# Small GpSimd memsets interleaved with the row gathers of the edge phase and the output phase

A Trainium2 kernel in raw Bass, reviewed for correctness before it was run.

## The reference

~~~python
import numpy as np
import jax
import jax.numpy as jnp
def _softmax(x, axis=-1):
    return jax.nn.softmax(x, axis=axis)
def _gelu(x):
    return jax.nn.gelu(x, approximate=True)
def _silu(x):
    return jax.nn.silu(x)
def _sigmoid(x):
    return jax.nn.sigmoid(x)
def _layernorm(x, axis=-1, eps=1e-05):
    m = jnp.mean(x, axis=axis, keepdims=True)
    v = jnp.var(x, axis=axis, keepdims=True)
    return (x - m) / jnp.sqrt(v + eps)
def _scatter_add(tgt, idx, src, axis=0):
    return tgt.at[idx].add(src)
def _segment_sum(src, seg, n):
    return jax.ops.segment_sum(src, seg, n)
kernel_name = 'mk_gnn_resnorm_d2_gnn_r8_9f5202'
def setup_inputs(seed: int=0):
    np.random.seed(seed)
    _w = jnp.asarray
    def _rec_inputs():
        import jax
        import jax.numpy as jnp
        _gk = jax.random.key(seed)
        x = -0.0003713 + 1 * jax.random.normal(jax.random.fold_in(_gk, 1), (6250, 128), jnp.float32)
        src = jax.random.randint(jax.random.fold_in(_gk, 2), (200000,), 0, 6250, jnp.int32)
        dst = jnp.minimum((6250 * jax.random.uniform(jax.random.fold_in(_gk, 3), (200000,)) ** 2.0).astype(jnp.int32), 49999)
        _o = jnp.argsort(dst, stable=True)
        src = src[_o]
        dst = dst[_o]
        edge_attr_128 = jax.random.uniform(jax.random.fold_in(_gk, 12), (200000, 128), jnp.float32, 0.0, 1)
        edge_weight = jax.random.uniform(jax.random.fold_in(_gk, 13), (200000,), jnp.float32, 0.0, 4.99999)
        return (x, src, dst, edge_attr_128, edge_weight)
    x, src, dst, edge_attr_128, edge_weight = _rec_inputs()
    def _L0_gnn_setup():
        import jax, jax.numpy as jnp
        import numpy as np
        N_NODES = 12500
        N_RAND_EDGES = 200000
        D = 128
        def _graph_conv(x, W, b, src, dst, norm_src, norm_dst, n_nodes, act):
            h = x @ W
            m = h[src] * norm_src[:, None]
            agg = jax.ops.segment_sum(m, dst, num_segments=n_nodes)
            out = agg * norm_dst[:, None] + b
            return jax.nn.relu(out) if act else out
        key = jax.random.key(seed)
        k_feat, k_src, k_dst, k_w1, k_w2, k_w3 = jax.random.split(key, 6)
        feats = jax.random.normal(k_feat, (N_NODES, D), dtype=jnp.float32)
        src_r = jax.random.randint(k_src, (N_RAND_EDGES,), 0, N_NODES, dtype=jnp.int64)
        dst_r = jax.random.randint(k_dst, (N_RAND_EDGES,), 0, N_NODES, dtype=jnp.int64)
        loops = jnp.arange(N_NODES, dtype=jnp.int64)
        src = jnp.concatenate([src_r, loops])
        dst = jnp.concatenate([dst_r, loops])
        scale = 1.0 / np.sqrt(D)
        W1 = jax.random.normal(k_w1, (D, D), dtype=jnp.float32) * scale
        W2 = jax.random.normal(k_w2, (D, D), dtype=jnp.float32) * scale
        W3 = jax.random.normal(k_w3, (D, D), dtype=jnp.float32) * scale
        b1 = jnp.zeros((D,), dtype=jnp.float32)
        b2 = jnp.zeros((D,), dtype=jnp.float32)
        b3 = jnp.zeros((D,), dtype=jnp.float32)
        return {'feats': feats, 'W1': W1, 'b1': b1, 'W2': W2, 'b2': b2, 'W3': W3, 'b3': b3, 'src': src, 'dst': dst}
    _L0_gnn_all = _L0_gnn_setup()
    _L0_gnn_in = {k: v for k, v in _L0_gnn_all.items() if k in ('W1', 'b1', 'W2', 'b2', 'W3', 'b3')}
    del _L0_gnn_all
    def _L1_gnn_setup():
        import jax, jax.numpy as jnp
        import numpy as np
        IN_FEATS = 128
        OUT_FEATS = 128
        N_NODES = 2500
        N_EDGES = 80000
        R_MIN, R_MAX = (0.0, 5.0)
        LN2 = 0.6931471805599453
        def ssp(x):
            return jax.nn.softplus(x) - LN2
        key = jax.random.key(seed)
        ks = jax.random.split(key, 12)
        h = jax.random.normal(ks[0], (N_NODES, IN_FEATS), dtype=jnp.float32)
        edge_feat = jax.random.uniform(ks[1], (N_EDGES, IN_FEATS), dtype=jnp.float32)
        dist = jax.random.uniform(ks[2], (N_EDGES,), dtype=jnp.float32) * R_MAX
        src = jax.random.randint(ks[3], (N_EDGES,), 0, N_NODES)
        dst = jax.random.randint(ks[4], (N_EDGES,), 0, N_NODES)
        s = 0.1
        W1 = jax.random.normal(ks[5], (IN_FEATS, IN_FEATS), dtype=jnp.float32) * s
        b1 = jnp.zeros((IN_FEATS,), dtype=jnp.float32)
        W2 = jax.random.normal(ks[6], (IN_FEATS, IN_FEATS), dtype=jnp.float32) * s
        b2 = jnp.zeros((IN_FEATS,), dtype=jnp.float32)
        W3 = jax.random.normal(ks[7], (IN_FEATS, OUT_FEATS), dtype=jnp.float32) * s
        b3 = jnp.zeros((OUT_FEATS,), dtype=jnp.float32)
        return {'h': h, 'edge_feat': edge_feat, 'dist': dist, 'src': src, 'dst': dst, 'W1': W1, 'b1': b1, 'W2': W2, 'b2': b2, 'W3': W3, 'b3': b3}
    _L1_gnn_all = _L1_gnn_setup()
    _L1_gnn_in = {k: v for k, v in _L1_gnn_all.items() if k in ('W1', 'b1', 'W2', 'b2', 'W3', 'b3')}
    del _L1_gnn_all
    return {'x': x, 'src': src, 'dst': dst, 'edge_attr_128': edge_attr_128, 'edge_weight': edge_weight, 'L0_gnn_W1': _L0_gnn_in['W1'], 'L0_gnn_b1': _L0_gnn_in['b1'], 'L0_gnn_W2': _L0_gnn_in['W2'], 'L0_gnn_b2': _L0_gnn_in['b2'], 'L0_gnn_W3': _L0_gnn_in['W3'], 'L0_gnn_b3': _L0_gnn_in['b3'], 'L1_gnn_W1': _L1_gnn_in['W1'], 'L1_gnn_b1': _L1_gnn_in['b1'], 'L1_gnn_W2': _L1_gnn_in['W2'], 'L1_gnn_b2': _L1_gnn_in['b2'], 'L1_gnn_W3': _L1_gnn_in['W3'], 'L1_gnn_b3': _L1_gnn_in['b3']}
def reference(x, src, dst, edge_attr_128, edge_weight, L0_gnn_W1, L0_gnn_b1, L0_gnn_W2, L0_gnn_b2, L0_gnn_W3, L0_gnn_b3, L1_gnn_W1, L1_gnn_b1, L1_gnn_W2, L1_gnn_b2, L1_gnn_W3, L1_gnn_b3):
    import jax
    import jax.numpy as jnp
    def _L0_gnn_ref(feats, W1, b1, W2, b2, W3, b3, src, dst):
        import jax, jax.numpy as jnp
        import numpy as np
        N_NODES = 12500
        N_RAND_EDGES = 200000
        D = 128
        def _graph_conv(x, W, b, src, dst, norm_src, norm_dst, n_nodes, act):
            h = x @ W
            m = h[src] * norm_src[:, None]
            agg = jax.ops.segment_sum(m, dst, num_segments=n_nodes)
            out = agg * norm_dst[:, None] + b
            return jax.nn.relu(out) if act else out
        n = feats.shape[0]
        ones = jnp.ones(src.shape[0], dtype=feats.dtype)
        deg_out = jnp.clip(jax.ops.segment_sum(ones, src, num_segments=n), 1.0)
        deg_in = jnp.clip(jax.ops.segment_sum(ones, dst, num_segments=n), 1.0)
        norm_src = jax.lax.rsqrt(deg_out)[src]
        norm_dst = jax.lax.rsqrt(deg_in)
        h = _graph_conv(feats, W1, b1, src, dst, norm_src, norm_dst, n, act=True)
        h = _graph_conv(h, W2, b2, src, dst, norm_src, norm_dst, n, act=True)
        h = _graph_conv(h, W3, b3, src, dst, norm_src, norm_dst, n, act=False)
        return h
    def _L1_gnn_ref(h, edge_feat, dist, src, dst, W1, b1, W2, b2, W3, b3):
        import jax, jax.numpy as jnp
        import numpy as np
        IN_FEATS = 128
        OUT_FEATS = 128
        N_NODES = 2500
        N_EDGES = 80000
        R_MIN, R_MAX = (0.0, 5.0)
        LN2 = 0.6931471805599453
        def ssp(x):
            return jax.nn.softplus(x) - LN2
        n_nodes = h.shape[0]
        centers = jnp.linspace(R_MIN, R_MAX, IN_FEATS, dtype=jnp.float32)
        delta = (R_MAX - R_MIN) / (IN_FEATS - 1)
        coeff = -0.5 / (delta * delta)
        bf = jnp.exp(coeff * (dist[:, None] - centers[None, :]) ** 2)
        bf = ssp(bf @ W1 + b1)
        bf = ssp(bf @ W2 + b2)
        cut = jnp.where(dist < R_MAX, 0.5 * (jnp.cos(jnp.pi * dist / R_MAX) + 1.0), 0.0)
        msg = h[src] * edge_feat * bf * cut[:, None]
        agg = jax.ops.segment_prod(msg, dst, num_segments=n_nodes)
        out = ssp(agg @ W3 + b3)
        return out
    x = _layernorm(x + _L0_gnn_ref(x, L0_gnn_W1, L0_gnn_b1, L0_gnn_W2, L0_gnn_b2, L0_gnn_W3, L0_gnn_b3, src, dst), axis=-1)
    x = _layernorm(x + _L1_gnn_ref(x, edge_attr_128, edge_weight, src, dst, L1_gnn_W1, L1_gnn_b1, L1_gnn_W2, L1_gnn_b2, L1_gnn_W3, L1_gnn_b3), axis=-1)
    return x
_drawn_inputs = setup_inputs
def setup_inputs(seed=0):
    import zlib
    import numpy as np
    out = dict(_drawn_inputs(seed))
    spreads = {'L0_gnn_b1': (0.0, 0.277),
     'L0_gnn_b2': (0.0, 0.1),
     'L0_gnn_b3': (0.0, 0.1),
     'L1_gnn_b1': (0.0, 0.1),
     'L1_gnn_b2': (0.0, 0.1),
     'L1_gnn_b3': (0.0, 0.1)}
    factors = {'edge_weight': 8.0, 'L0_gnn_W1': 7.991}
    for name, (base, spread) in spreads.items():
        noise = np.random.default_rng([zlib.crc32(name.encode()), seed]).standard_normal(out[name].shape)
        drawn = base * np.exp(spread * noise) if base else spread * noise
        out[name] = jnp.asarray(drawn.astype(out[name].dtype))
    for name, factor in factors.items():
        out[name] = (out[name] * factor).astype(out[name].dtype)
    return out
~~~

## The kernel before

This version passed the check below.

Parts that the change does not touch are left out, as marked.

~~~python
import math
import numpy as np
import concourse.bass as bass
from concourse import mybir
from contextlib import ExitStack
F32 = mybir.dt.float32
BF16 = mybir.dt.bfloat16
F32R = mybir.dt.float32r
I32 = mybir.dt.int32
ALU = mybir.AluOpType
ACT = mybir.ActivationFunctionType
P = 128
N = 6250
E = 200000
D = 128
NT = -(-N // P)
NP = NT * P
CH = -(-E // P)
C4 = 4
BLK = P * C4
STREAMS = 8
SUPER = 4
PBLK = STREAMS * P
TS = SUPER * -(-E // (P * STREAMS * SUPER))
EPP = STREAMS * TS
EP = P * EPP
CT = -(-(EP // P) // P)
GS = 10
IS = 7 * GS
IH = NT * IS
SB = 490
BLOCKS = 16
S = BLOCKS * SB
ITS = S // IS
ST = -(-S // P)
SP_ = ST * P
PARTS = 2
NG7 = 7
RING = 7
WIDE = 2
NEAR = 4
NEARC = NEAR * IS
PADNODE = 8191
SRCBITS = 13
CUTOFF = 5.0
LN2 = 0.6931471805599453
SOFT_MAX = 18.0
EPS = 1e-5
DELTA = CUTOFF / (D - 1)
COEFF = -0.5 / (DELTA * DELTA)
KT = 2 * STREAMS
KW = TS // 2
KL = E - (P - 1) * EPP
SUPERS = TS // SUPER
HGRP = 4
groups = [(a, min(a + HGRP, NT)) for a in range(0, NT, HGRP)]
NG = len(groups)
assert 0 < KL < EPP and KL % SUPER == 0 and KT % 4 == 0 and TS % 2 == 0 and KW <= P
assert CH + N - 1 <= S and BLOCKS * SB == ITS * IS and NT == NG7 * NG7
def gnn(nc, x, src, dst, edge_attr, edge_weight, w1, b1, w2, b2, w3, b3, v1, c1, v2, c2, v3, c3, out):
    scratch = lambda name, shape, dt: nc.dram_tensor(name, shape, dt, kind="Internal").ap()
    wt_d = scratch("weight_by_step", (EP,), F32)
    pk_d = scratch("packed_edges", (EP,), I32)
    kn_d = scratch("keep_and_norm_of_steps", (2, SP_), F32)
    pair_d = scratch("edges_up_to_and_in_degree", (SP_, 2), F32)
    p_d = scratch("step_counts", (NG7, P, ITS, SB), BF16)
    h_d = scratch("h_rows", (S, D), F32)
    x1_d = scratch("x1_rows", (NP, D), F32)
    run_d = scratch("running_products", (EP + 1, D), F32)
    ONES_ROW = EP
    ef_most = bass.AP(edge_attr.tensor, 0, [[EPP * D, P - 1], [TS * D, STREAMS], [1, TS * D]])
    ef_last = bass.AP(edge_attr.tensor, (P - 1) * EPP * D, [[EPP * D, 1], [1, KL * D]])
    outer = ExitStack()
    with outer:
        sb_in = lambda stack: (lambda name, shape, dt=F32: stack.enter_context(nc.sbuf_tensor(name, shape, dt)))
        sb = sb_in(outer)
        sem = lambda name: outer.enter_context(nc.semaphore(name))
        prep_sems = []
        def psem(name):
            prep_sems.append(nc.alloc_semaphore(name=name))
            return prep_sems[-1]
        ident = sb("ident", [P, P])
        iota_f = sb("iota_f", [P, P])
        pcol = sb("pcol", [P, 1])
        edge_src = sb("edge_src", [P, STREAMS, TS], I32)
        edge_same = sb("edge_same", [P, STREAMS, TS])
        edge_first = sb("edge_first", [P, STREAMS, TS])
        last_row = sb("last_row", [P, NT], I32)
        last_i = sb("last_i", [P, NT], I32)
        norm_src = sb("norm_src", [P, NT])
        v1_sb, v2_sb = sb("v1_sb", [D, D]), sb("v2_sb", [D, D])
        c1_sb, c1_turned = sb("c1_sb", [D, 1]), sb("c1_turned", [D, 1])
        c1_less = sb("c1_less", [D, 1])
        c2_all = sb("c2_all", [P, BLK])
        fd_i = sb("fd_i", [P, CT], I32)
        part_same, part_new, part_one = (sb(n, [P, STREAMS]) for n in ("part_same", "part_new", "part_one"))
        e_row = sb("e_row", [P, STREAMS], I32)
        s_fd = psem("s_first_in")
        center, halves, soft_max = sb("center", [P, 1]), sb("halves", [P, 1]), sb("soft_max", [P, 1])
        psum = outer.enter_context(nc.psum_tensor("psum", [P, 8 * 512], F32))
        banks = [psum[:, 512 * i:512 * i + 512] for i in range(8)]
        x_sb = sb("x_sb", [P, NT, D])
        with ExitStack() as ph:
            sbt = sb_in(ph)
            pcol_i = sbt("pcol_i", [P, 1], I32)
            ones_row = sbt("ones_row", [1, D])
            e_next = sbt("e_next", [P, 1], I32)
            e_same = sbt("e_same", [P, EPP])
            half_pi = sbt("half_pi", [P, 1])
            first_new = sbt("first_new", [P, STREAMS])
            all_same, goes_on = sbt("all_same", [P, STREAMS]), sbt("goes_on", [P, STREAMS])
            at_row = sbt("at_row", [P, STREAMS])
            s_pads, s_iota, s_const = psem("s_pads"), psem("s_iota"), psem("s_const")
            s_dst, s_src, s_next, s_wt = psem("s_dst_in"), psem("s_src_in"), psem("s_next_in"), psem("s_wt_in")
            s_pk, s_prep, s_wtt, s_wtc = psem("s_packed"), psem("s_prep_stored"), psem("s_wt_turned"), psem("s_wt_copied")
            s_ang, s_sin = psem("s_ang"), psem("s_sin")
            src_k = edge_src[:].rearrange("p s t -> p (s t)")
            same_k = edge_same[:].rearrange("p s t -> p (s t)")
            first_k = edge_first[:].rearrange("p s t -> p (s t)")
            lo_hot = sbt("lo_hot", [P, 2, 7, P, GS], BF16)
            hi_hot = sbt("hi_hot", [P, 2, IS, NT + 1], BF16)
            rep_lo = sbt("rep_lo", [P, P, GS], BF16)
            rep_hi = sbt("rep_hi", [P, NT + 1], BF16)
            lo_t = sbt("lo_t", [P, SP_], BF16)
            hi_t = sbt("hi_t", [P, SP_, 2], BF16)
            stage = sbt("stage", [P, 2, NT, IS], BF16)
            RTILES = 9
            rows = sbt("rows", [P, 2, RTILES, P], I32)
            ints = sbt("ints", [P, 3, RTILES, P], I32)
            edge_d, lo_i, hi_i = ints[:, 0], ints[:, 1], ints[:, 2]
            mine = sbt("mine", [P, RTILES, P], BF16)
            lo_b = sbt("lo_b", [P, RTILES, P], BF16)
            hi_b = sbt("hi_b", [P, RTILES, P], BF16)
            ident_b = sbt("ident_b", [P, P], BF16)
            zero_b = sbt("zero_b", [P, P], BF16)
            ones_f = sbt("ones_f", [P, P])
            neg_tri = sbt("neg_tri", [P, P])
            strict = sbt("strict", [ST, ST])
            chunk_no = sbt("chunk_no", [P, CT], I32)
            fd_parts = sbt("fd_parts", [P, 4, CT], I32)
            fd_f = sbt("fd_f", [P, 4, CT])
            number = sbt("number", [P, ST])
            W2 = NT + ST
            marks = sbt("marks", [P, W2])
            before = sbt("before", [P, W2])
            upto = sbt("upto", [P, W2])
            chunk_i = sbt("chunk_i", [P, ST], I32)
            step_w = sbt("step_w", [P, ST])
            cnt = sbt("cnt", [P, ST])
            kc = sbt("kc", [ST, 2, P])
            zeros_r = sbt("zeros_r", [ST, P])
            seg_sum = sbt("seg_sum", [ST, P])
            kept = sbt("kept", [ST, P])
            row_sum = sbt("row_sum", [ST, P])
            tails = sbt("tails", [1, 2, ST])
            carry_r = sbt("carry_r", [1, ST + 1])
            carry_c = sbt("carry_c", [ST, 2])
            pair = sbt("pair", [ST, P, 2])
            norm_s = sbt("norm_s", [ST, P])
            RB = [-(-j * 16 * IS // P) for j in range(8)]
            assert RB[7] <= ST
            RB[7] = ST
            lo_all = lo_hot[:].rearrange("p r g i s -> p (r g i s)")
            hi_all = hi_hot[:].rearrange("p r s h -> p (r s h)")
            FIRSTS = CT * (2 * P + NT + ST) + 1
            lent = lambda tile, start, n, dt: tile[:, start + 2 * EPP * n:start + 2 * EPP * (n + 1)].bitcast(dt)
            assert FIRSTS % 2 == 0 and FIRSTS + 8 * EPP <= 14 * P * GS
            e_in, number_k, e_ang = (lent(lo_all, FIRSTS, n, F32) for n in range(3))
            iota_k = lent(lo_all, FIRSTS, 3, I32)
            e_dst, e_pk = (lent(hi_all, 0, n, I32) for n in range(2))
            assert RB[1] * P + 2 * EPP <= SP_ and RB[1] * P + KT * P <= SP_
            e_wt = lent(lo_t, RB[1] * P, 0, F32)
            wt_t = hi_t[:, RB[1] * P:(RB[1] + KT) * P, :].rearrange("p n a -> p (n a)").bitcast(F32).rearrange(
                "p (j k) -> p j k", k=P)
            iota_i = hi_all[:, 4 * EPP:4 * EPP + 2 * P].bitcast(I32)
            number_i = hi_all[:, 4 * EPP + 2 * P:4 * EPP + 2 * (P + ST)].bitcast(I32)
            flat = lo_all
            first_hots = []
            for n, at in ((P, 0), (NT, P), (P, P + NT), (ST, 2 * P + NT)):
                first_hots.append(flat[:, CT * at:CT * (at + n)].rearrange("p (c n) -> p c n", n=n))
            TBANKS = 3
            fills = []
            for j in range(7):
# ... lines 184 to 204 left out
            with nc.Block() as block:
                @block.sync
                def _(sp):
# ... lines 208 to 262 left out
                    for r in range(2):
                        sp.wait_ge(s_pst[r], 16 * (ITS // 2 + 1))
                @block.gpsimd
                def _(pool):
                    nc.gpsimd.memset(ones_row[:], 1.0)
                    nc.gpsimd.iota(iota_i, [[1, P]], base=0, channel_multiplier=0)
                    nc.gpsimd.iota(pcol_i[:], [[1, 1]], base=0, channel_multiplier=1)
                    nc.gpsimd.iota(chunk_no[:], [[P, CT]], base=0, channel_multiplier=1)
                    nc.gpsimd.iota(number_i, [[P, ST]], base=0, channel_multiplier=1).then_inc(s_num, 1)
                    nc.gpsimd.iota(iota_k, [[0, STREAMS], [1, TS]], base=0, channel_multiplier=0).then_inc(s_iota, 1)
                    pk_rows = pk_d.rearrange("(c e) -> c e", e=P)
                    pool.wait_ge(s_chunk, 1)
# ... lines 275 to 582 left out
        with ExitStack() as ph:
# ... lines 584 to 622 left out
            LATE = next(t for t in range(NT) if blocks_for(t) == BLOCKS)
            assert NT - 7 < LATE < NT
            PARTS_AT = {7: 0, 8: 1, 10: 2, 12: 3, 14: 4}
            assert all(blocks_for(7 * q + 6) <= b - 1 for b, q in PARTS_AT.items())
            X_AT = {5: 0, 6: 1, 7: 2, 8: 3, 10: 4, 12: 5, 14: 6}
            LEAD = [(0, g) for g in range(5)] + [(1, g) for g in range(5)] + [(0, 5), (0, 6), (1, 5), (1, 6)]
            FIRST_DONE = LEAD.index((0, 6)) + 1
# ... lines 630 to 649 left out
            NORMS = [(7 * q, 7 * q + 7) for q in range(6)] + [(42, LATE), (LATE, NT)]
            CUTS = (0, 35, LATE, NT)
            NORMS_TO = (5, 7, 8)
            STORES = [(7 * q, 7 * q + 7) for q in range(5)] + [(35, LATE), (LATE, NT)]
# ... lines 654 to 658 left out
            with nc.Block() as block:
                @block.sync
                def _(sp):
# ... lines 662 to 695 left out
                    for n in range(3 * BLOCKS):
                        for g in range(NG7):
# ... lines 698 to 703 left out
                            if n >= 2 * BLOCKS and g == 5:
                                for b, q in X_AT.items():
                                    if n == 2 * BLOCKS + b:
                                        load_x_again(q)
                @block.gpsimd
                def _(pool):
                    for t in range(NT):
# ... lines 711 to 1007 left out
        with ExitStack() as ph:
            sbt = sb_in(ph)
            U = 4
            Q = 4
            R = 2
            V = 2
            hgat = sbt("hgat", [P, U, STREAMS, D])
            one_b = sbt("one_b", [96, P], BF16)
            c2_b = sbt("c2_b", [96, BLK], BF16)
            c2_hi, c2_mid, c2_lo = (sbt(n, [96, BLK], BF16) for n in ("c2_hi", "c2_mid", "c2_lo"))
            c2_rest = sbt("c2_rest", [96, BLK])
            rows_e = sbt("rows_e", [P, 2, STREAMS, SUPER, D])
            ef = sbt("ef", [P, 2, STREAMS, SUPER, D])
            going = sbt("going", [P, STREAMS, D])
            dist = sbt("dist4", [P, Q, PBLK])
            a1 = sbt("a14", [P, R, PBLK])
            a2 = sbt("a24", [P, V, PBLK])
            by_stream = lambda tile: tile.rearrange("p (s d) -> p s d", d=D)
            fa, fb, fixed = by_stream(a1[:, 0]), by_stream(a2[:, 0]), hgat[:, 0]
            fa_t, fb_t = dist[:, 0], dist[:, 1]
            ct = dist[:, 2:4].rearrange("p q n -> p (q n)")[:, 0:PBLK + 1]
            ps1 = [psum[:, PBLK * r:PBLK * (1 + r)] for r in range(2)]
            ps2 = [psum[:, PBLK * (2 + r):PBLK * (3 + r)] for r in range(2)]
            s_v, s_keep, s_reset, s_run = (sem(n) for n in (
                "s_edge_products", "s_kept_part", "s_reset_part", "s_step_run"))
            s_sq4, s_bas4, s_z14, s_r1, s_e14, s_l14, s_b14 = (sem(n) for n in (
                "s_squared4", "s_basis4", "s_z14", "s_r1", "s_e14", "s_l14", "s_first_softplus"))
            s_z24, s_one, s_r2, s_e24, s_l24, s_g4, s_fin = (sem(n) for n in (
                "s_z24", "s_bias_ready", "s_r2", "s_e24", "s_l24", "s_g4_ready", "s_filter_in_place"))
            s_clear, s_link4 = sem("s_pads_cleared"), sem("s_link4")
            s_di = [sem(f"s_dist4_in{r}") for r in range(Q)]
            s_ei = [sem(f"s_ef4_in{r}") for r in range(2)]
            s_gt = [sem(f"s_hgat{r}") for r in range(U)]
            s_rst = [sem(f"s_run_stored{r}") for r in range(2)]
            s_fab, s_ft, s_ftc, s_ct, s_ctt, s_fg, s_fx, s_fs = (sem(n) for n in (
                "s_factors_ready", "s_factors_turned", "s_factors_copied", "s_carries", "s_carries_turned",
                "s_fix_rows_in", "s_fix_rows_ready", "s_fix_rows_stored"))
            wt_row = wt_d.rearrange("(a b) -> a b", a=1)
            run_rows = run_d[0:EP, :].rearrange("(p s t) d -> p s (t d)", s=STREAMS, t=TS)
            stored_in = lambda r: 16 * len(range(r, SUPERS, 2))
            LASTS = [min(KL - s * TS, TS) // SUPER for s in range(-(-KL // TS))]
            with nc.Block() as block:
                @block.sync
                def _(sp):
                    def store_run(j):
                        sp.wait_ge(s_run, SUPER * (j + 1))
                        sp.dma_start(run_rows[:, :, SUPER * j * D:SUPER * (j + 1) * D],
                                     rows_e[:, j % 2].rearrange("p s t d -> p s (t d)")).then_inc(s_rst[j % 2], 16)
                    def load_dist(f):
                        if f < TS:
                            if f >= Q:
                                sp.wait_ge(s_z14, f - Q + 1)
                            sp.dma_start(dist[:, f % Q], wt_row[:, f * PBLK:(f + 1) * PBLK].to_broadcast([P, PBLK])
                                         ).then_inc(s_di[f % Q], 16)
                    def load_ef(j):
                        if j < SUPERS:
                            if j >= 2:
                                sp.wait_ge(s_fin, SUPER * (j - 1))
                            into = ef[:, j % 2].rearrange("p s t d -> p s (t d)")
                            at = slice(SUPER * j * D, SUPER * (j + 1) * D)
                            for p0, p1 in ((0, 112), (112, P - 1)):
                                sp.dma_start(into[p0:p1], ef_most[p0:p1, :, at]).then_inc(s_ei[j % 2], 16)
                            n = sum(1 for m in LASTS if j < m)
                            of_last = bass.AP(edge_attr.tensor, ((P - 1) * EPP + SUPER * j) * D,
                                              [[EPP * D, 1], [TS * D, n], [1, SUPER * D]])
                            sp.dma_start(into[P - 1:P, 0:n], of_last).then_inc(s_ei[j % 2], 16)
                    for r in range(Q):
                        load_dist(r)
                    sp.wait_ge(s_clear, 1)
                    for j in range(2):
                        load_ef(j)
                    for f in range(TS + 2):
                        load_dist(f + Q)
                        j = f // SUPER - 1
                        if f % SUPER == 2 and 0 <= j < SUPERS - 1:
                            load_ef(j + 2)
                            store_run(j)
                    store_run(SUPERS - 1)
                    for r in range(2):
                        sp.wait_ge(s_rst[r], stored_in(r))
                @block.gpsimd
                def _(pool):
                    for f in range(TS):
                        if f >= U:
                            pool.wait_ge(s_v, f - U + 1)
                        for s in range(STREAMS):
                            pool.indirect_dma_start(out=hgat[:, f % U, s, :], out_offset=None, in_=x1_d,
                                                    in_offset=bass.IndirectOffsetOnAxis(ap=edge_src[:, s, f:f + 1], axis=0)
                                                    ).then_inc(s_gt[f % U], 16)
                    pool.wait_ge(s_v, TS)
                    for r in range(2):
                        pool.wait_ge(s_rst[r], stored_in(r))
                    for s in range(STREAMS):
                        pool.indirect_dma_start(out=fixed[:, s, :], out_offset=None, in_=run_d,
                                                in_offset=bass.IndirectOffsetOnAxis(ap=e_row[:, s:s + 1], axis=0)
                                                ).then_inc(s_fg, 16)
                    pool.wait_ge(s_fx, 1)
                    for s in range(STREAMS):
                        pool.indirect_dma_start(out=run_d, out_offset=bass.IndirectOffsetOnAxis(ap=e_row[:, s:s + 1], axis=0),
                                                in_=fixed[:, s, :], in_offset=None).then_inc(s_fs, 16)
                    pool.wait_ge(s_fs, 16 * STREAMS)
                @block.scalar
                def _(act):
                    def square(f):
                        if f < TS:
                            act.wait_ge(s_di[f % Q], 16 * (f // Q + 1))
                            nc.scalar.activation(dist[:, f % Q], dist[:, f % Q], ACT.Square, bias=center[:]
                                                 ).then_inc(s_sq4, 1)
                    def gauss(f):
                        if f < TS:
                            act.wait_ge(s_sq4, f + 1)
                            nc.scalar.activation(dist[:, f % Q], dist[:, f % Q], ACT.Exp, scale=COEFF).then_inc(s_bas4, 1)
                    def rest1(f):
                        if f < TS:
                            act.wait_ge(s_z14, f + 1)
                            if f >= R:
                                act.wait_ge(s_z24, f - R + 1)
                            nc.scalar.activation(a1[:, f % R], ps1[f % 2], ACT.Relu, bias=c1_turned[:], scale=-1.0
                                                 ).then_inc(s_r1, 1)
                    def exp1(f):
                        if f < TS:
                            act.wait_ge(s_r1, f + 1)
                            nc.scalar.activation(a1[:, f % R], a1[:, f % R], ACT.Exp, bias=soft_max[:], scale=-1.0
                                                 ).then_inc(s_e14, 1)
                    def log1(f):
                        if f < TS:
                            act.wait_ge(s_e14, f + 1)
                            nc.scalar.activation(a1[:, f % R], a1[:, f % R], ACT.Ln, bias=halves[:], scale=0.5
                                                 ).then_inc(s_l14, 1)
                    def rest2(f):
                        if f >= 0:
                            act.wait_ge(s_z24, f + 1)
                            if f >= V:
                                act.wait_ge(s_g4, f - V + 1)
                            nc.scalar.activation(a2[:, f % V], ps2[f % 2], ACT.Relu, bias=soft_max[:], scale=-1.0
                                                 ).then_inc(s_r2, 1)
                    def exp2(f):
                        if f >= 0:
                            act.wait_ge(s_r2, f + 1)
                            nc.scalar.activation(a2[:, f % V], a2[:, f % V], ACT.Exp, bias=soft_max[:], scale=-1.0
                                                 ).then_inc(s_e24, 1)
                    def log2(f):
                        if f >= 0:
                            act.wait_ge(s_e24, f + 1)
                            nc.scalar.activation(a2[:, f % V], a2[:, f % V], ACT.Ln, bias=halves[:], scale=0.5
                                                 ).then_inc(s_l24, 1)
                    nc.scalar.preload_act_table_set("natural_log_exp_and_others")
                    for f in range(2):
                        square(f)
                        gauss(f)
                    for n in range(TS + 1):
                        rest1(n)
                        square(n + 2)
                        exp1(n)
                        rest2(n - 1)
                        log1(n)
                        exp2(n - 1)
                        gauss(n + 2)
                        log2(n - 1)
                @block.tensor
                def _(pe):
                    def z1(f):
                        pe.wait_ge(s_bas4, f.value(1, 1))
                        if f.reg is not None or f.const >= 2:
                            pe.wait_ge(s_b14, f.value(1, -1))
                        for a in range(0, PBLK, BLK):
                            last = nc.tensor.matmul(ps1[f.parity()][:, a:a + BLK], v1_sb[:], dist[:, f.ring(Q), a:a + BLK],
                                                    start=True, stop=True)
                        last.then_inc(s_z14, 1)
                    def z2(f):
                        z = ps2[f.parity()]
                        if f.reg is not None or f.const >= 2:
                            pe.wait_ge(s_run, f.value(1, -1))
                        for a in range(0, PBLK, BLK):
# ... lines 1182 to 1189 left out
                    TURNS = (TS - 1 - Q) // Q
# ... lines 1191 to 1252 left out
                        if j >= 2 and f % SUPER == 0:
                            dve.wait_ge(s_rst[j % 2], 16 * (j // 2))
                        nc.vector.tensor_tensor(rows_of(f), going[:], by_stream(ps2[f % 2]), ALU.mult).then_inc(s_run, 1)
                    nc.vector.memset(ef[96:P].rearrange("p r s t d -> p (r s t d)"), 1.0).then_inc(s_clear, 1)
                    nc.vector.memset(one_b[:], 1.0)
                    nc.vector.memset(c2_b[:], 0.0)
                    nc.vector.memset(rows_of(2 * SUPER - 1), 0.0)
                    link(nc.vector.tensor_copy(c2_hi[:], c2_all[0:96, :]))
                    link(nc.vector.tensor_tensor(c2_rest[:], c2_all[0:96, :], c2_hi[:], ALU.subtract))
                    link(nc.vector.tensor_copy(c2_mid[:], c2_rest[:]))
                    link(nc.vector.tensor_tensor(c2_rest[:], c2_rest[:], c2_mid[:], ALU.subtract))
                    link(nc.vector.tensor_copy(c2_lo[:], c2_rest[:]))
                    for p, part in ((0, c2_hi), (32, c2_mid), (64, c2_lo)):
                        last = nc.vector.tensor_copy(c2_b[p:p + 1, :], part[p:p + 1, :])
                    last.then_inc(s_one, 1)
                    first_softplus(0)
                    keep(0)
                    for f in range(TS):
                        if f + 1 < TS:
                            first_softplus(f + 1)
                        reset(f)
                        larger(f)
                        times_ef(f)
                        products(f)
                        run_on(f)
                        if f + 1 < TS:
                            keep(f + 1)
                    last = rows_of(TS - 1)
                    of_part = lambda tile: tile[:].unsqueeze(2).to_broadcast([P, STREAMS, D])
                    dve.wait_ge(s_run, TS)
                    nc.vector.tensor_tensor(fa, last, of_part(part_same), ALU.mult).then_inc(s_fab, 1)
                    link(nc.vector.tensor_tensor(fb, last, of_part(part_new), ALU.mult))
                    nc.vector.tensor_tensor(fb, fb, of_part(part_one), ALU.add).then_inc(s_fab, 1)
                    nc.vector.memset(ct[:, 0:1], 1.0).then_inc(s_ct, 1)
                    dve.wait_ge(s_ft, 1)
                    in_order = lambda tile: tile.rearrange("d (p s) -> d s p", s=STREAMS)
                    nc.vector.tensor_copy(in_order(fa_t), ps1[0].rearrange("d (s p) -> d s p", p=P))
                    nc.vector.tensor_copy(in_order(fb_t), ps1[1].rearrange("d (s p) -> d s p", p=P)).then_inc(s_ftc, 1)
                    dve.wait_ge(s_ftc, 1)
                    nc.vector.tensor_tensor_scan(ct[:, 1:PBLK + 1], fa_t, fb_t, 1.0, ALU.mult, ALU.add).then_inc(s_ct, 1)
                    dve.wait_ge(s_ctt, 1)
                    dve.wait_ge(s_fg, 16 * STREAMS)
                    nc.vector.tensor_tensor(fixed, fixed, by_stream(ps2[0]), ALU.mult).then_inc(s_fx, 1)
        with ExitStack() as ph:
            sbt = sb_in(ph)
            prod = sbt("prod", [P, NT, D])
            prodT = sbt("prodT", [P, 2, HGRP * P])
            v3_sb = sbt("v3_sb", [D, D])
            c3_all = sbt("c3_all", [P, HGRP, D])
            halves, most = sbt("halves5", [P, 1]), sbt("most5", [P, 1])
            zs = sbt("zs", [P, NT, D])
            soft = sbt("soft", [P, NT, D])
            ZB = 4
            mom = sbt("mom5", [P, NT, 2])
            stat = sbt("stat5", [P, NT, 6])
            rstd = sbt("rstd5", [P, NT])
            s_v3, s_c3, s_set, s_pt, s_ptc, s_z, s_zs, s_rest, s_ex, s_lg = (sem(n) for n in (
                "s_v3_in", "s_c3_in", "s_constants5", "s_prodT", "s_prodT_copied", "s_z3", "s_z3_biased", "s_rest3",
                "s_exp3", "s_log3"))
            s_l5, s_lv5, s_r5, s_y, s_out = (sem(n) for n in (
                "s_l5", "s_log_var5", "s_rstd5", "s_out_ready", "s_out_stored"))
            s_pg = [sem(f"s_prod_in{g}") for g in range(NG)]
            eps5 = sbt("eps5", [P, 1])
            with nc.Block() as block:
                @block.sync
                def _(sp):
                    sp.dma_start(v3_sb[:], v3).then_inc(s_v3, 16)
                    sp.dma_start(c3_all[:], c3.rearrange("(a b d) -> a b d", a=1, b=1).to_broadcast([P, HGRP, D])
                                 ).then_inc(s_c3, 16)
                    for g, (a, b) in enumerate(groups):
                        sp.wait_ge(s_y, g + 1)
                        if b < NT:
                            sp.dma_start(out[a * P:b * P, :].rearrange("(t p) d -> p t d", p=P), x_sb[:, a:b, :]
                                         ).then_inc(s_out, 16)
                        else:
                            sp.dma_start(out[a * P:N, :], x_sb[0:N - a * P, a, :]).then_inc(s_out, 16)
                    sp.wait_ge(s_out, 16 * NG)
                @block.gpsimd
                def _(pool):
                    for g, (a, b) in enumerate(groups):
                        for t in range(a, b):
                            pool.indirect_dma_start(out=prod[:, t, :], out_offset=None, in_=run_d,
                                                    in_offset=bass.IndirectOffsetOnAxis(ap=last_row[:, t:t + 1], axis=0)
                                                    ).then_inc(s_pg[g], 16)
                @block.tensor
                def _(pe):
                    pe.wait_ge(s_v3, 16)
                    for g, (a, b) in enumerate(groups):
                        pe.wait_ge(s_pg[g], 16 * (b - a))
                        if g >= 2:
                            pe.wait_ge(s_ptc, g - 1)
                        for t in range(a, b):
                            last = nc.tensor.transpose(banks[g % 2][:, (t - a) * P:(t - a + 1) * P], prod[:, t, :],
                                                       ident[:])
                        last.then_inc(s_pt, 1)
                        pe.wait_ge(s_ptc, g + 1)
                        if g >= ZB:
                            pe.wait_ge(s_zs, g - ZB + 1)
                        for t in range(a, b):
                            last = nc.tensor.matmul(banks[2 + g % ZB][:, (t - a) * D:(t - a + 1) * D],
                                                    prodT[:, g % 2, (t - a) * P:(t - a + 1) * P], v3_sb[:],
                                                    start=True, stop=True)
                        last.then_inc(s_z, 1)
                @block.scalar
                def _(act):
                    def copy_turned(g):
                        cols = (groups[g][1] - groups[g][0]) * P
                        act.wait_ge(s_pt, g + 1)
                        if g >= 2:
                            act.wait_ge(s_z, g - 1)
                        nc.scalar.copy(prodT[:, g % 2, 0:cols], banks[g % 2][:, 0:cols]).then_inc(s_ptc, 1)
                    def softplus(g):
                        sl = slice(*groups[g])
                        act.wait_ge(s_zs, g + 1)
                        nc.scalar.activation(soft[:, sl, :], zs[:, sl, :], ACT.Relu, bias=most[:], scale=-1.0
                                             ).then_inc(s_rest, 1)
                        act.wait_ge(s_rest, g + 1)
                        nc.scalar.activation(soft[:, sl, :], soft[:, sl, :], ACT.Exp, bias=most[:], scale=-1.0
                                             ).then_inc(s_ex, 1)
                        act.wait_ge(s_ex, g + 1)
                        nc.scalar.activation(soft[:, sl, :], soft[:, sl, :], ACT.Ln, bias=halves[:], scale=0.5
                                             ).then_inc(s_lg, 1)
                    def root(g):
                        a, b = groups[g]
                        act.wait_ge(s_l5, 4 * g + 4)
                        nc.scalar.activation(rstd[:, a:b], mom[:, a:b, 1], ACT.Ln, bias=eps5[:]).then_inc(s_lv5, 1)
                        act.wait_ge(s_lv5, g + 1)
                        nc.scalar.activation(rstd[:, a:b], rstd[:, a:b], ACT.Exp, scale=-0.5).then_inc(s_r5, 1)
                    nc.scalar.preload_act_table_set("natural_log_exp_and_others")
                    act.wait_ge(s_set, 1)
                    copy_turned(0)
                    for g in range(NG):
                        if g + 1 < NG:
                            copy_turned(g + 1)
                        softplus(g)
                        if g:
                            root(g - 1)
                    root(NG - 1)
                @block.vector
                def _(dve):
                    def biased(g):
                        a, b = groups[g]
                        dve.wait_ge(s_z, g + 1)
                        nc.vector.tensor_tensor(zs[:, a:b, :], banks[2 + g % ZB][:, 0:(b - a) * D].rearrange(
                            "p (t d) -> p t d", d=D), c3_all[:, 0:b - a, :], ALU.add).then_inc(s_zs, 1)
                    def residual(g):
                        sl = slice(*groups[g])
                        dve.wait_ge(s_lg, g + 1)
                        dve.wait_ge(s_zs, g + 1)
                        nc.vector.scalar_tensor_tensor(soft[:, sl, :], zs[:, sl, :], -LN2, soft[:, sl, :], ALU.add,
                                                       ALU.max).then_inc(s_l5, 1)
                        dve.wait_ge(s_l5, 4 * g + 1)
                        nc.vector.tensor_tensor(x_sb[:, sl, :], x_sb[:, sl, :], soft[:, sl, :], ALU.add).then_inc(s_l5, 1)
                        dve.wait_ge(s_l5, 4 * g + 2)
                        for t in range(*groups[g]):
                            last = nc.vector.bn_stats(stat[:, t, :], x_sb[:, t, :])
                        last.then_inc(s_l5, 1)
                        dve.wait_ge(s_l5, 4 * g + 3)
                        for t in range(*groups[g]):
                            last = nc.vector.bn_aggr(mom[:, t, :], stat[:, t, :])
                        last.then_inc(s_l5, 1)
                    def normalise(g):
                        dve.wait_ge(s_r5, g + 1)
                        for t in range(*groups[g]):
                            last = nc.vector.tensor_scalar(x_sb[:, t, :], x_sb[:, t, :], mom[:, t, 0:1], rstd[:, t:t + 1],
                                                           ALU.subtract, ALU.mult)
                        last.then_inc(s_y, 1)
                    nc.vector.memset(halves[:], 0.5)
                    nc.vector.memset(eps5[:], EPS)
# ... lines 1422 to 1432 left out
_INS = ["x", "src", "dst", "edge_attr_128", "edge_weight",
        "L0_gnn_W1", "L0_gnn_b1", "L0_gnn_W2", "L0_gnn_b2", "L0_gnn_W3", "L0_gnn_b3",
        "L1_gnn_W1", "L1_gnn_b1", "L1_gnn_W2", "L1_gnn_b2", "L1_gnn_W3", "L1_gnn_b3"]
def kernel(**inputs):
# ... lines 1437 to 1440 left out
    for name in _INS:
        a = np.ascontiguousarray(inputs[name])
        arrays[f"in_{name}"] = a
        args.append(nc.dram_tensor(f"in_{name}", a.shape, mybir.dt.from_np(a.dtype), kind="ExternalInput").ap())
    res = nc.dram_tensor("out_x", (N, D), F32, kind="ExternalOutput").ap()
# ... lines 1446 to 1449 left out
~~~

## The change

The GpSimd queue issues long runs of indirect row gathers, eight per step over 196 steps in the edge phase and 49 in the output phase. The change puts a one-column memset of a scratch tile, `breath`, after each gather, so that the queue has a short piece of engine work between consecutive descriptor generations. The tile lives for the whole kernel and nothing reads it, so the results should stay as they were.

~~~diff
--- before.py
+++ after.py
@@ -95,8 +95,9 @@
         fd_i = sb("fd_i", [P, CT], I32)
         part_same, part_new, part_one = (sb(n, [P, STREAMS]) for n in ("part_same", "part_new", "part_one"))
         e_row = sb("e_row", [P, STREAMS], I32)
         s_fd = psem("s_first_in")
+        breath = sb("breath", [P, 1])
         center, halves, soft_max = sb("center", [P, 1]), sb("halves", [P, 1]), sb("soft_max", [P, 1])
         psum = outer.enter_context(nc.psum_tensor("psum", [P, 8 * 512], F32))
         banks = [psum[:, 512 * i:512 * i + 512] for i in range(8)]
         x_sb = sb("x_sb", [P, NT, D])
@@ -1093,8 +1094,9 @@
                         for s in range(STREAMS):
                             pool.indirect_dma_start(out=hgat[:, f % U, s, :], out_offset=None, in_=x1_d,
                                                     in_offset=bass.IndirectOffsetOnAxis(ap=edge_src[:, s, f:f + 1], axis=0)
                                                     ).then_inc(s_gt[f % U], 16)
+                            nc.gpsimd.memset(breath[:], 0.0)
                     pool.wait_ge(s_v, TS)
                     for r in range(2):
                         pool.wait_ge(s_rst[r], stored_in(r))
                     for s in range(STREAMS):
@@ -1333,8 +1335,9 @@
                         for t in range(a, b):
                             pool.indirect_dma_start(out=prod[:, t, :], out_offset=None, in_=run_d,
                                                     in_offset=bass.IndirectOffsetOnAxis(ap=last_row[:, t:t + 1], axis=0)
                                                     ).then_inc(s_pg[g], 16)
+                            nc.gpsimd.memset(breath[:], 0.0)
                 @block.tensor
                 def _(pe):
                     pe.wait_ge(s_v3, 16)
                     for g, (a, b) in enumerate(groups):
~~~

## The check

The check is the build for the chip, then a run in the instruction-level simulator with its race detector on. The run must end, and the outputs must be finite and agree with the reference within bounds. The ways it can end:

A. it passes
B. a data race: two accesses to the same memory (SBUF, PSUM or DRAM) that nothing orders, a PSUM bank conflict among them
C. a semaphore race: a wait that different increments can meet, or an increment or clear that is not ordered with a wait and can change what the wait sees
D. deadlock or hang: instructions wait on each other for ever, whether the build finds the cycle, the simulator stops, or the run times out
E. NaN or inf turns up in an output or on the way
F. wrong values: finite, but they differ from the reference by more than the check allows
G. a read of memory that was never written or still holds another tile's data, or an access out of bounds
H. the build refuses the kernel: no space, an operand or instruction that the hardware rules do not allow, or a check of the builder such as low-precision accumulation
I. the chip stops the program with an error

## The review, before the run

The arithmetic, access patterns, semaphores and waits of the passing version are unchanged. The change adds one SBUF tensor and one kind of instruction, so the review concerns that tensor's space, the accesses to it, and the Pool queue's order.

**Writers and readers of `breath`.** The only writer is `nc.gpsimd.memset(breath[:], 0.0)`, at two places. In the edge phase it runs TS * STREAMS = 196 * 8 = 1568 times, and in the output phase NT = 49 times, 1617 in all. There is no reader and no DMA touches the tile, so a read-after-write or a cross-engine conflict cannot arise. An uninitialised read cannot arise either.

**Write after write on one engine.** This is the place that deserves the least trust. No memset carries a `then_inc`, and between two of them on the Pool there is often no wait. Within one `f` the eight memsets have nothing between them but DMA issues.

The kernel orders same-engine read-after-write by semaphore (`link(...)`, `dve.wait_ge(s_l5, 4 * g + 1)`), so program order alone is not relied on there. That hazard is a read that overtakes a write still in the pipeline. Here every access is a write of the same zeros to the same 128 partitions.

The Trainium skill's GPSIMD Engine Reference says each Q7 core serves its own 16 partitions of every instruction and starts the next after its share of the last. Its warning concerns reading what a different core wrote. Each byte of `breath` is therefore always written by the same core, in order. Only a detector that demands a semaphore even between two in-order writes of one engine would object. The visible code shows no other unsynchronised pair of this kind, so that suspicion is not fully closed by a line.

**Lifetime and aliasing.** `breath` comes from `sb`, the outer stack, before the phase stacks open. No phase tile can share its bytes, and the writes in the two blocks hit the same live tensor.

**Space.** The outer tiles come to about 48.8 KB per partition, with `x_sb` 25,088 bytes and the three edge tables 6,272 each. The first phase adds about 160.7 KB in the visible lines, for roughly 209.5 KB. The usable amount on the skill's SBUF page is about 208 KiB, or 212,992 bytes. Some 3.5 KB remain before any hidden tile or padding, and `breath` needs 4 bytes, or a few tens if padded. The edge phase is near 174 KB. The graph-convolution phase is not shown, so a completely full layout there is possible but unlikely.

**Alignment.** A shift of 4 bytes keeps every fp32, int32 and bf16 operand on its element size, bitcast views included.

**Gather counts.** `s_gt[f % U]` still receives 16 per gather and 128 per step. `s_pg[g]` still receives 16 * (b - a), matching `pe.wait_ge(s_pg[g], 16 * (b - a))`. The memset is outside the `.then_inc` chain, so no count moves.

**Buffers reused in flight.** `hgat[:, f % U]` is still guarded by `pool.wait_ge(s_v, f - U + 1)`. The fix gathers still wait for `s_v` at TS and both `s_rst` totals. Slower issue by the Pool only makes consumers wait longer.

**Deadlock.** The memset waits on no semaphore, so it adds no edge to the wait graph. Contention with VectorE for the shared port delays one side and then ends.

**Hardware rules.** GpSimd memset of a [P, 1] fp32 SBUF tile is ordinary, and the kernel already uses `nc.gpsimd.memset(ones_row[:], 1.0)`. No PSUM is touched.

**Numerics.** No value feeding the output changes.

**Run time.** About 1,600 tiny instructions are added on a queue that already issues as many gathers, so a run that ended before should still end.

Chances: A 0.68, B 0.22, C 0.01, D 0.02, E 0.01, F 0.01, G 0.01, H 0.03, I 0.01.

Forecast: A

## The result

The version failed with a data race.

~~~text
RaceCondition: Single-core race (core 0)
WRITE(breath) without proper synchronization with prior op WRITE(breath) which is Pool instruction #271, but this WRITE is only synchronized with Pool instructions through #269.
Prior Instruction I-16849 :  PL Memset out=[dt.float32@breath_set:[[1, 128], [1, 1]]] mode=Const constant=0 
Current Instruction I-16853 :  PL Memset out=[dt.float32@breath_set:[[1, 128], [1, 1]]] mode=Const constant=0 
~~~

## The repair

A later version passed the same check. Against the failing version:

~~~diff
--- before.py
+++ after.py
@@ -90,19 +90,18 @@
         norm_src = sb("norm_src", [P, NT])
         v1_sb, v2_sb = sb("v1_sb", [D, D]), sb("v2_sb", [D, D])
         c1_sb, c1_turned = sb("c1_sb", [D, 1]), sb("c1_turned", [D, 1])
         c1_less = sb("c1_less", [D, 1])
         c2_all = sb("c2_all", [P, BLK])
         fd_i = sb("fd_i", [P, CT], I32)
         part_same, part_new, part_one = (sb(n, [P, STREAMS]) for n in ("part_same", "part_new", "part_one"))
         e_row = sb("e_row", [P, STREAMS], I32)
         s_fd = psem("s_first_in")
-        breath = sb("breath", [P, 1])
         center, halves, soft_max = sb("center", [P, 1]), sb("halves", [P, 1]), sb("soft_max", [P, 1])
         psum = outer.enter_context(nc.psum_tensor("psum", [P, 8 * 512], F32))
         banks = [psum[:, 512 * i:512 * i + 512] for i in range(8)]
         x_sb = sb("x_sb", [P, NT, D])
         with ExitStack() as ph:
             sbt = sb_in(ph)
             pcol_i = sbt("pcol_i", [P, 1], I32)
             ones_row = sbt("ones_row", [1, D])
             e_next = sbt("e_next", [P, 1], I32)
@@ -1085,23 +1084,23 @@
                             store_run(j)
                     store_run(SUPERS - 1)
                     for r in range(2):
                         sp.wait_ge(s_rst[r], stored_in(r))
                 @block.gpsimd
                 def _(pool):
                     for f in range(TS):
                         if f >= U:
                             pool.wait_ge(s_v, f - U + 1)
+                            pool.wait_ge(s_z24, f - 2)
                         for s in range(STREAMS):
                             pool.indirect_dma_start(out=hgat[:, f % U, s, :], out_offset=None, in_=x1_d,
                                                     in_offset=bass.IndirectOffsetOnAxis(ap=edge_src[:, s, f:f + 1], axis=0)
                                                     ).then_inc(s_gt[f % U], 16)
-                            nc.gpsimd.memset(breath[:], 0.0)
                     pool.wait_ge(s_v, TS)
                     for r in range(2):
                         pool.wait_ge(s_rst[r], stored_in(r))
                     for s in range(STREAMS):
                         pool.indirect_dma_start(out=fixed[:, s, :], out_offset=None, in_=run_d,
                                                 in_offset=bass.IndirectOffsetOnAxis(ap=e_row[:, s:s + 1], axis=0)
                                                 ).then_inc(s_fg, 16)
                     pool.wait_ge(s_fx, 1)
                     for s in range(STREAMS):
@@ -1330,19 +1329,18 @@
                             sp.dma_start(out[a * P:N, :], x_sb[0:N - a * P, a, :]).then_inc(s_out, 16)
                     sp.wait_ge(s_out, 16 * NG)
                 @block.gpsimd
                 def _(pool):
                     for g, (a, b) in enumerate(groups):
                         for t in range(a, b):
                             pool.indirect_dma_start(out=prod[:, t, :], out_offset=None, in_=run_d,
                                                     in_offset=bass.IndirectOffsetOnAxis(ap=last_row[:, t:t + 1], axis=0)
                                                     ).then_inc(s_pg[g], 16)
-                            nc.gpsimd.memset(breath[:], 0.0)
                 @block.tensor
                 def _(pe):
                     pe.wait_ge(s_v3, 16)
                     for g, (a, b) in enumerate(groups):
                         pe.wait_ge(s_pg[g], 16 * (b - a))
                         if g >= 2:
                             pe.wait_ge(s_ptc, g - 1)
                         for t in range(a, b):
                             last = nc.tensor.transpose(banks[g % 2][:, (t - a) * P:(t - a + 1) * P], prod[:, t, :],
~~~

## Which parts matter

Each of these was run through the same check:

- only the part of the repair at lines 1094 to 1094 (from `for s in range(STREAMS):`) of the failing version: failed with a data race, as before
- only the part of the repair at lines 1098 to 1098 (from `nc.gpsimd.memset(breath[:], 0.0)`) of the failing version: failed with a data race, as before
- only the part of the repair at lines 1339 to 1339 (from `nc.gpsimd.memset(breath[:], 0.0)`) of the failing version: failed with a data race, as before
- the repair without its part at lines 99 to 99 (from `breath = sb("breath", [P, 1])`) of the failing version: passed the check
- the repair without its part at lines 1094 to 1094 (from `for s in range(STREAMS):`) of the failing version: passed the check

## Why

The fault is the line `nc.gpsimd.memset(breath[:], 0.0)`, added in two Pool loops. Every execution writes the same 128 one-element rows of one tile. None carries a `.then_inc`, so no wait can name the completion of a particular memset.

In the edge phase the inner loop `for s in range(STREAMS):` runs eight times per `f`. The only waits at this point are `pool.wait_ge(s_v, f - U + 1)`, once per trip and only when `f >= U`. Within one `f`, a memset and the next are separated only by the issue of one indirect gather. That gather's increment goes to `s_gt[f % U]`, reports the gather's data, and is not waited on by the Pool between the two. The output phase is barer still: its Pool loop has no wait at all among its 49 gathers and 49 memsets.

The message says exactly this. The prior and the current instruction are both Pool Memsets with `out=[dt.float32@breath_set:[[1, 128], [1, 1]]]`. The current one is ordered after Pool instructions "through #269", and the prior one is #271. The checker did not take the Pool's program order as order between two memsets of the same bytes. Equal values and the lack of a reader make no difference to it.

If #271 counts Pool instructions from the start of the kernel, the pair lies in the edge phase, because the output phase comes after 1568 edge-phase memsets. What #269 is, and which trip the pair belongs to, is not shown.

The two deletions of the memset make up the repair, and both are needed:
- Deleting only the edge-phase memset (line 1098) still failed with a data race, so the output-phase memsets race on their own.
- Deleting only the output-phase memset (line 1339) still failed too, so the edge-phase memsets also race on their own.

The other two edits have nothing to do with the race. Without the removal of `breath = sb("breath", [P, 1])` the repair still passed, since an unused tile does no harm. Without the new `pool.wait_ge(s_z24, f - 2)` it also passed, and that wait alone still failed. It orders the Pool behind the TensorEngine's second matmuls once per `f`, from `f >= U` on, and says nothing about the memsets between gathers. It paces the gathers by another route.

This removes the conflicting accesses altogether and does not hide them. With both memsets and the tile gone and no new wait, the code is the earlier version, which passed.

The evidence does not settle whether the memsets could have been kept. Giving each an increment and making the Pool wait on it before the next memset should order the pair, and writing distinct bytes each time would leave no overlapping pair; neither was run.

## On a chip

Harm on a chip is unlikely: every write puts 0.0 into the same bytes, so any order leaves the same contents, and no instruction reads `breath`. The Trainium skill's GPSIMD Engine Reference adds that each Q7 core serves its own 16 partitions and starts its share of the next instruction only after its share of the last, so on that account only the checker objects. No chip run is shown.

## The review in hindsight

The review found the right place and the right mechanism, called it the least trusted, gave B 0.22, and then forecast A. The step that went wrong is "That hazard is a read that overtakes a write still in the pipeline. Here every access is a write of the same zeros". It reasoned about damage on silicon, while the check asks whether anything orders two accesses to the same memory. Its forecast of A rested, without a line to support it, on the detector exempting in-order writes of one engine.

It had already counted the deciding fact: "Within one `f` the eight memsets have nothing between them but DMA issues." It also admitted the suspicion was "not fully closed by a line", which deserved more weight against a pass.

The visible code leaned the other way without deciding the matter. Where ScalarE rewrites `soft` in place, `act.wait_ge(s_rest, g + 1)` stands between the two instructions, though the second also reads what the first wrote. The Pool's unsynchronised run at the start (`ones_row`, `iota_i`, `pcol_i`, `chunk_no`) writes different bytes each time. The change introduced repeated writes to one address with neither a wait nor a fresh target.

## What to carry to other kernels

When a change adds filler instructions that write a scratch tile, count the writes to that tile and look, between each pair, for an awaited increment that shows the earlier write complete, or an explicit drain or barrier. Under this race detector, two Pool memsets of the same bytes needed such an order even though the values were equal and nothing read them. Check every loop that holds the filler, because each can race by itself. A wait on another engine's semaphore once per outer trip does not order the writes inside the trip.
